# A change to a kernel

A Trainium2 kernel in raw Bass. Each change is traced through the code before it is run; then its result is given, and at the end why.

## The inputs

From the reference program:

~~~python
kernel_name = 'mk_gnn_ffn_d4_gnn_r64_d198d8'
~~~

The reference program's inputs, by name, type and shape:

~~~text
x: float32 [128, 768]
src: int32 [4224]
dst: int32 [4224]
edge_weight: float32 [4224]
L0_gnn_W1: float32 [768, 6144]
L0_gnn_a_src1: float32 [8, 768]
L0_gnn_a_dst1: float32 [8, 768]
L0_gnn_b1: float32 [6144]
L0_gnn_W2: float32 [6144, 768]
L0_gnn_a_src2: float32 [1, 768]
L0_gnn_a_dst2: float32 [1, 768]
L0_gnn_b2: float32 [768]
L0_ffn_v_w: float32 [768]
L0_ffn_v_b: float32 []
L0_ffn_gate_w: float32 [768, 8]
L0_ffn_gate_b: float32 [8]
L0_ffn_w1: float32 [8, 768, 48]
L0_ffn_b1: float32 [8, 48]
L0_ffn_w2: float32 [8, 48, 768]
L0_ffn_b2: float32 [8, 768]
L0_ffn_out_w: float32 [2, 768]
L0_ffn_out_b: float32 [768]
L0_ffn_bk_scale: float32 [768]
L1_gnn_W: float32 [768, 768]
L1_gnn_b: float32 [768]
L1_ffn_Wg: float32 [768, 4]
L1_ffn_bg: float32 [4]
L1_ffn_Wge: float32 [4, 768, 8]
L1_ffn_bge: float32 [4, 8]
L1_ffn_W1: float32 [32, 768, 48]
L1_ffn_b1: float32 [32, 48]
L1_ffn_W2: float32 [32, 48, 768]
L1_ffn_b2: float32 [32, 768]
L2_gnn_Wd: float32 [768, 24]
L2_gnn_bd: float32 [24]
L2_gnn_Wu: float32 [24, 768]
L2_gnn_bu: float32 [768]
L2_gnn_W1: float32 [768, 256]
L2_gnn_b1: float32 [256]
L2_gnn_W2: float32 [256, 768]
L2_gnn_b2: float32 [768]
L2_ffn_w_in: float32 [64, 768]
L2_ffn_g_in: float32 [768]
L2_ffn_w_out: float32 [768, 32]
L2_ffn_g_out: float32 [32]
L3_gnn_W1: float32 [768, 768]
L3_gnn_b1: float32 [768]
L3_gnn_W2: float32 [768, 768]
L3_gnn_b2: float32 [768]
L3_ffn_wq: float32 [768, 768]
L3_ffn_bq: float32 [768]
L3_ffn_wk: float32 [768, 768]
L3_ffn_bk: float32 [768]
L3_ffn_wv: float32 [768, 768]
L3_ffn_bv: float32 [768]
L3_ffn_wo: float32 [768, 768]
L3_ffn_bo: float32 [768]
L3_ffn_ln1_g: float32 [768]
L3_ffn_ln1_b: float32 [768]
L3_ffn_ln2_g: float32 [768]
L3_ffn_ln2_b: float32 [768]
L3_ffn_fc1_w: float32 [48, 768]
L3_ffn_fc1_b: float32 [48]
L3_ffn_fc2_w: float32 [768, 48]
L3_ffn_fc2_b: float32 [768]
L3_ffn_r_ln_g: float32 [768]
L3_ffn_r_ln_b: float32 [768]
L3_ffn_r_in_w: float32 [512, 768]
L3_ffn_r_in_b: float32 [512]
L3_ffn_r_o1_w: float32 [512, 1024]
L3_ffn_r_o1_b: float32 [512]
L3_ffn_r_o2_w: float32 [256, 512]
L3_ffn_r_o2_b: float32 [256]
L3_ffn_r_o3_w: float32 [4, 256]
L3_ffn_r_o3_b: float32 [4]
L3_ffn_lra_down: float32 [3, 256, 768]
L3_ffn_lra_up: float32 [3, 768, 256]
~~~

## The kernel

This version passes the check below. Parts that the changes do not touch are left out, as marked.

~~~python
import concourse.bass as bass
from concourse import mybir
from contextlib import ExitStack
F32 = mybir.dt.float32
BF16 = mybir.dt.bfloat16
I32 = mybir.dt.int32
ALU = mybir.AluOpType
ACT = mybir.ActivationFunctionType
AX = mybir.AxisListType
P = 128
D = 768
C = D // P
# ... lines 13 to 15 left out
EC = EDGES // P
HEADS1 = 8
WIN = 512
# ... lines 19 to 31 left out
BIT = 32
RHD = 512
AH, AD = 12, 64
MLP = 48
HALVES = ((0, WIN), (WIN, D))
EVEN = D // 2
POSITION = [0, 4, 1, 5, 2, 6, 3, 7, 8, 10, 9, 11]
# ... lines 39 to 75 left out
def build(nc, a, out):
    ctx = ExitStack()
    with ctx:
        def sb(name, shape, dt=F32):
            return ctx.enter_context(nc.sbuf_tensor(name, shape, dt))
        def sem(name):
            return ctx.enter_context(nc.semaphore(name))
# ... lines 83 to 86 left out
        xT = sb("xT", [P, C, P])
# ... lines 88 to 90 left out
        g4 = sb("g4", [P, D])
        h1 = sb("h1", [P, 2 * D])
        h2 = sb("h2", [P, 2 * D])
        avec = sb("avec", [P, 2 * D])
# ... lines 95 to 130 left out
        ps = ctx.enter_context(nc.psum_tensor("ps", [P, 8 * WIN], F32))
        def bank(n, w=WIN, off=0, rows_=P):
            return ps[0:rows_, n * WIN + off:n * WIN + off + w]
        def head_psum(par):
            return ps[:, 0:D] if par == 0 else ps[:, WIN + 256:WIN + 256 + D]
        def score_ps(at):
            return ps[:, at * P:(at + 1) * P] if at < 10 else ps[:, (at + 2) * P:(at + 3) * P]
        def hat_at(c):
            return bank(4 + c // 2, P, c % 2 * P) if c < 5 else bank(7, P)
        ident = shiftm[:, P:2 * P]
# ... lines 141 to 146 left out
        state = h2[:, 384:416]
        prod = h2[:, 512:672]
        w_in_q = g2[:, 256:448].bitcast(BF16)
        w_out_q = g3[0:BIT, 256:640].bitcast(BF16)
        bits = h2[:, 0:384].bitcast(BF16)
        bitsT = h2[:, 384:768].bitcast(BF16)
        SMALL = 16 * 7
        S = {}
        def s(name):
            if name not in S:
                S[name] = sem(name)
            return S[name]
# ... lines 159 to 166 left out
        for u, parts in enumerate(UNITS):
# ... lines 168 to 193 left out
        fc2T = h1[:, 0:C * (MLP + 1)]
        lower, upper = slice(0, MLP + 1), slice(64, 64 + MLP + 1)
        woT, wo_mid = h1[:, 512:512 + C * BIT], h1[0:2 * BIT, D:D + EVEN]
        y_two = g1[:, 2 * P:2 * P + 2 * BIT]
        def even(at, n):
            return bank(at + n, EVEN)
# ... lines 200 to 221 left out
        def _(sp):
            def load_avec(h):
                wait(sp, "alpha_ready", h)
                sp.dma_start(avec[:], a["gat_a"][bass.ds(h, 1), :].broadcast_to([P, 2 * D])).then_inc(S["avec_in"], 16)
# ... lines 226 to 271 left out
            for n, (lo, hi) in enumerate(HALVES):
# ... lines 273 to 276 left out
        def _(pool):
            def link(ins):
                chained(pool, "pool_step", ins)
            def inverse_root(k, root=rstd[:], of=var[:], half=mhalf):
                pool.wait_ge(s("var_ready"), k)
                pool.tensor_tensor(root, of, half, ALU.pow).then_inc(s("rstd_ready"), 1)
# ... lines 283 to 290 left out
            pool.tensor_copy(identb[:], ident).then_inc(s("constants"), 1)
# ... lines 292 to 342 left out
            load_row(avec[:], "l1_b1", 2 * D)
# ... lines 344 to 348 left out
            pool.dma_start(g4[0:BIT, :], a["l2_wout"]).then_inc(s("in_wout"), 16)
# ... lines 350 to 356 left out
            load_row(avec[:, 0:D], "l3_b1")
            load_row(avec[:, D:2 * D], "bv")
# ... lines 359 to 368 left out
            load_row(avec[:, 0:D], "bo")
            inverse_root(11)
        @block.scalar
        def _(act):
            def copy(dst, src):
                return nc.scalar.activation(dst, src, ACT.Copy)
            def link(ins):
                chained(act, "act_step", ins)
            def part_T(k):
                for n in (0, 2):
                    act.wait_ge(s("T_ps"), 3 * k - 2 + n)
                    copy(xT[:, 2 * n:2 * n + 2, :], bank(4 + n, 2 * P).rearrange("p (c n) -> p c n", n=P)) \
# ... lines 381 to 388 left out
            def head_rows(h, par):
# ... lines 390 to 393 left out
                copy(h1[:, par * D:(par + 1) * D], head_psum(par)).then_inc(S["h_rows"], 1)
# ... lines 395 to 398 left out
            def head_attnT(h, par):
                wait(act, "attnT_ps", h + 1)
                copy(attnT[:, par, :], bank(7, P, 384)).then_inc(S["attnT_ready"], 1)
# ... lines 402 to 410 left out
            for n, name in enumerate(("dst", "src")):
# ... lines 412 to 431 left out
            copy(h1[:, 0:WIN], bank(4)).then_inc(s("gat2_rows"), 1)
# ... lines 433 to 438 left out
            nc.scalar.activation(h1[:, 0:H0], h1[:, 0:H0], ACT.Gelu_apprx_tanh).then_inc(s("gelu0"), 1)
            act.wait_ge(s("hid0_ps"), 1)
            copy(h1[:, H0:2 * H0], ps[:, 4 * WIN:4 * WIN + H0]).then_inc(s("hid0T"), 1)
            act.wait_ge(s("l2_ps"), 1)
            copy(wuT, bank(6, C * (DOWN + 1))).then_inc(s("l2_copied"), 1)
            act.wait_ge(s("l2_ps"), 2)
            copy(up_first, bank(1, HID2, 0, DOWN + 1)).then_inc(s("l2_copied"), 1)
# ... lines 446 to 451 left out
            def hidden_gelu(g):
                act.wait_ge(s("hid1_ready"), g + 1)
                nc.scalar.activation(h1[:, g * H0:(g + 1) * H0], h1[:, g * H0:(g + 1) * H0], ACT.Gelu) \
                    .then_inc(s("gelu1"), 1)
            def hidden_T(g):
                act.wait_ge(s("hid1_ps"), g + 1)
                copy(h2[:, g * H0:(g + 1) * H0], bank(4 + g % 2, H0)).then_inc(s("hid1T"), 1)
# ... lines 459 to 467 left out
            copy(woT, bank(7, C * BIT)).then_inc(s("early_copied"), 1)
# ... lines 469 to 474 left out
            for t in range(4):
                last = copy(h1[t // 2 * BIT:(t // 2 + 1) * BIT, D + t % 2 * D // 4:D + (t % 2 + 1) * D // 4],
                            ps[t * BIT:(t + 1) * BIT, 3 * WIN:3 * WIN + D // 4])
            last.then_inc(s("early_copied"), 1)
            act.wait_ge(s("l2_ps"), 6)
            copy(g3[:, 0:HID2], bank(2, HID2)).then_inc(s("l2_copied"), 1)
# ... lines 481 to 485 left out
            for n, signal in enumerate(("T_outer_ready", "T_inner_ready", "T_outer_ready")):
                act.wait_ge(s("T_ps"), 16 + n)
                nc.scalar.activation(xT[:, 2 * n:2 * n + 2, :], bank(4 + n, 2 * P).rearrange("p (c n) -> p c n", n=P),
                                     ACT.Copy, scale=-1.0).then_inc(s(signal), 1)
            act.wait_ge(s("mlp_ps"), 1)
            copy(fold_row, bank(7, MLP, 0, 2)).then_inc(s("mlp_copied"), 1)
            act.wait_ge(s("bits_ps"), 1)
            copy(bitsT[:, 0:D // 2], bank(4, D // 4).bitcast(BF16)).then_inc(s("bitsT_ready"), 1)
            act.wait_ge(s("gated"), 1)
            nc.scalar.activation(g1[:, 2 * BIT:3 * BIT], g1[:, BIT:2 * BIT], ACT.Exp, scale=-1.0).then_inc(s("gate_exp"), 1)
            act.wait_ge(s("bits_ps"), 4)
            copy(zT[0:2 * BIT, :], bank(6, P, 2 * P, 2 * BIT)).then_inc(s("early_copied"), 1)
            for n in range(2):
                act.wait_ge(s("early_ps"), 4 + n)
                copy(g1[:, n * EVEN:(n + 1) * EVEN], even(2, n)).then_inc(s("early_copied"), 1)
            act.wait_ge(s("early_ps"), 7)
            nc.scalar.activation(xn[:, EVEN:D], even(2, 1), ACT.Relu).then_inc(s("early_copied"), 1)
            part_T(7)
            act.wait_ge(s("mlp_ps"), 2)
            copy(fold_rows, bank(7, 2 * MLP, 2 * P)).then_inc(s("mlp_copied"), 1)
            for c in range(C):
                nc.scalar.activation(fc1w[:, c, :], fc1w[:, c, :], ACT.Copy, scale=col("ln2_g", c))
            act.wait_ge(s("mlp_ps"), 3)
            copy(fc2T, bank(7, C * (MLP + 1))).then_inc(s("mlp_copied"), 1)
            nc.scalar.activation(cell("scrap"), mhalf[:], ACT.Gelu)
            act.wait_ge(s("xb_ready"), 4)
            act.wait_ge(s("mlp_ps"), 4)
            for part in (lower, upper):
                copy(row1[part, 0:EVEN], ps[part, 2 * WIN:2 * WIN + EVEN]).then_inc(s("mlp_copied"), 1)
            affine_T("zhatT_ps", xT[:].rearrange("p c n -> p (c n)"), "r_ln", "xrT")
            affine_T("zhatT_ps", g1, "ln1", "xaT")
            for f in range(4):
                act.wait_ge(s("rin_ps"), f + 1)
                nc.scalar.activation(h1[:, f * P:(f + 1) * P], bank(f % 2, P), ACT.Gelu, bias=col("r_in_b", f)) \
                    .then_inc(s("eT_ready"), 1)
            for f in range(4):
                act.wait_ge(s("ro1_ps"), f + 1)
                nc.scalar.activation(h1[:, 512 + f * P:512 + (f + 1) * P], bank(6 + f % 2, P), ACT.Gelu,
                                     bias=col("r_o1_b", f)).then_inc(s("h1T_ready"), 1)
            for f in range(2):
                act.wait_ge(s("ro2_ps"), f + 1)
                nc.scalar.activation(h1[:, 1024 + f * P:1024 + (f + 1) * P], bank(f % 2, P), ACT.Gelu,
                                     bias=col("r_o2_b", f)).then_inc(s("h2T_ready"), 1)
            for h in range(AH):
                if h % 4 == 0:
                    act.wait_ge(s("smax"), h // 4 + 1)
                if h == 0:
                    act.wait_ge(s("ro3_ps"), 1)
                nc.scalar.activation(h1[:, h * P:(h + 1) * P], score_ps(h), ACT.Exp,
                                     bias=cell("s_negmax", AH)[:, h:h + 1], scale=AD ** -0.5,
                                     accum_out=cell("s_sum", AH)[:, h:h + 1]).then_inc(s("sexp"), 1)
# ... lines 537 to 546 stand in the diff
                copy(xT[:, 2 * n:2 * n + 2, :], bank((6, 7, 4)[n], 2 * P).rearrange("p (c n) -> p c n", n=P)) \
                    .then_inc(s("T_outer_ready"), 1)
            act.wait_ge(s("mlp_rows"), 1)
            nc.scalar.activation(fold_rows[:, 0:MLP], fold_rows[:, MLP:2 * MLP], ACT.Gelu).then_inc(s("mlp_copied"), 1)
            act.wait_ge(s("mlp_ps"), 6)
            copy(zT[:], bank(5, P, 2 * P)).then_inc(s("mlp_copied"), 1)
            part_T(9)
        @block.vector
        def _(dve):
            def link(ins):
                chained(dve, "dve_step", ins)
            def statistics(n, src):
                lo, hi = HALVES[n]
                nc.vector.bn_stats(stats[:, n, :], src[:, lo:hi]).then_inc(S["dve_step"], 1)
                used["dve_step"] += 1
                if n == 1:
                    dve.wait_ge(S["dve_step"], used["dve_step"])
            def whiten(k):
                link(nc.vector.bn_aggr(mv[:], stats[:].rearrange("p a b -> p (a b)")))
                nc.vector.tensor_scalar(var[:], mv[:, 1:2], LN_EPS, None, ALU.add).then_inc(s("var_ready"), 1)
                dve.wait_ge(s("rstd_ready"), k)
            def normalise(k, dst, src, signal):
                whiten(k)
                for lo, hi in ((0, D // 2), (D // 2, D)):
                    nc.vector.tensor_scalar(dst[:, lo:hi], src[:, lo:hi], mv[:, 0:1], rstd[:], ALU.subtract, ALU.mult) \
                        .then_inc(s(signal), 1)
            def centre(k):
                link(nc.vector.bn_aggr(mv[:], stats[:].rearrange("p a b -> p (a b)")))
                nc.vector.tensor_scalar(var[:], mv[:, 1:2], LN_EPS, None, ALU.add).then_inc(s("var_ready"), 1)
                for lo, hi in ((0, D // 2), (D // 2, D)):
                    nc.vector.tensor_scalar(xn[:, lo:hi], x[:, lo:hi], mv[:, 0:1], None, ALU.subtract) \
                        .then_inc(s("xn_ready"), 1)
            def scaled(dst, product, bias):
                return nc.vector.scalar_tensor_tensor(out=dst, in0=product, scalar=rstd[:], in1=bias, op0=ALU.mult,
                                                      op1=ALU.add)
            def affine_T(name, dst, vectors, signal):
                for value, chunks in ((2, (2, 3)), (4, (5,))):
                    dve.wait_ge(s(name), value)
                    for c in chunks:
                        last = nc.vector.tensor_scalar(dst[:, c * P:(c + 1) * P], hat_at(c), col(vectors + "_g", c),
                                                       col(vectors + "_b", c), ALU.mult, ALU.add)
                    last.then_inc(s(signal + "_inner"), 1)
            def part_T(k):
                dve.wait_ge(s("T_ps"), 3 * k - 1)
                nc.vector.tensor_copy(xT[:, 2:4, :], bank(5, 2 * P).rearrange("p (c n) -> p c n", n=P)) \
                    .then_inc(s("T_inner_ready"), 1)
            dve.wait_ge(S["x_in"], 16)
            for n in range(2):
                statistics(n, x)
# ... lines 596 to 604 left out
            def head_alphas(h, par):
# ... lines 606 to 608 left out
                hp = h1[:, par * D:(par + 1) * D]
                link(nc.vector.tensor_tensor_reduce(g3[:], hp, avec[:, 0:D], 1.0, 0.0, ALU.mult, ALU.add,
                                                    alpha[:, par, 0:1]))
                nc.vector.tensor_tensor_reduce(g4[:], hp, avec[:, D:2 * D], 1.0, 0.0, ALU.mult, ALU.add,
# ... lines 613 to 630 left out
            def head_z(h):
# ... lines 632 to 634 left out
                nc.vector.tensor_tensor(g1[:].rearrange("p (c n) -> p c n", n=P),
                                        ps[:, 6 * WIN:6 * WIN + D].rearrange("p (c n) -> p c n", n=P),
# ... lines 637 to 639 left out
            def head_elu(h, par):
# ... lines 641 to 643 left out
                nc.vector.scalar_tensor_tensor(out=h2[:, par * D:(par + 1) * D], in0=g2[:], scalar=-1.0, in1=g1[:],
# ... lines 645 to 674 left out
            link(nc.vector.tensor_tensor(adj1T[:], count[:], ident, ALU.add))
            half_adjacency(0, adj1T)
            def weigh_edges(n):
                for at in range(20 * n, min(20 * n + 20, 3 * EC)):
                    e, k = at // 3, at % 3
                    last_ = nc.vector.tensor_scalar(oh_src[:, 1 + k, e, :], iotab, idxb[:, 1, e:e + 1], ewb[:, k, e:e + 1],
                                                    ALU.is_equal, ALU.mult)
                last_.then_inc(s("ew_rows"), 1)
# ... lines 683 to 691 left out
            for lv in range(7):
                for d, off in enumerate((P + 2 ** lv, P - 2 ** lv)):
# ... lines 694 to 700 left out
            for k in range(2):
                link(nc.vector.tensor_tensor_reduce(g3[:, 0:WIN], h1[:, 0:WIN], avec[:, k * D:k * D + WIN], 1.0, 0.0, ALU.mult,
                                                    ALU.add, share[:, k:k + 1]))
            dve.wait_ge(S["hprod"], 9)
            for k in range(2):
                link(nc.vector.tensor_tensor_reduce(g3[:, WIN:D], bank(5, D - WIN), avec[:, k * D + WIN:(k + 1) * D], 1.0, 0.0,
                                                    ALU.mult, ALU.add, share[:, 2 + k:3 + k]))
            nc.vector.tensor_tensor(alpha[:, 0, :], share[:, 0:2], share[:, 2:4], ALU.add).then_inc(S["alpha_ready"], 1)
            nc.vector.tensor_copy(h1[:, WIN:D], bank(5, D - WIN)).then_inc(S["h_rows"], 1)
# ... lines 710 to 712 left out
            link(nc.vector.tensor_tensor(adj2T[:], bank(3, P, P), ident, ALU.add))
# ... lines 714 to 716 left out
            def add_residual(k, at, base, worth_each=None):
                for n, (lo, hi) in enumerate(HALVES):
                    dve.wait_ge(s("rows_ps"), 2 * k - 1 + n)
                    part = ps[:, at + lo:at + hi]
# ... lines 721 to 812 left out
            scaled(h1[:, 0:H0], bank(0, H0), row("l0_b1")).then_inc(s("hid0_ready"), 1)
            green_level(3)
            dve.wait_ge(s("gelu0"), 1)
            nc.vector.tensor_tensor(grouped(h1[:, 0:H0], E0, F0), grouped(h1[:, 0:H0], E0, F0),
# ... lines 817 to 825 left out
            for m, (vector, block_, at) in enumerate(((pq[:, 0, :], w_blk, 0), (r_vec, q_blk, 2))):
                nc.vector.tensor_tensor(terms[:, 0:8].rearrange("p (c r) -> p c r", c=2)[:, :, at:at + 2],
# ... lines 828 to 855 left out
            add_residual(2, 2 * WIN, x)
# ... lines 857 to 876 left out
            def hidden_bias(g):
                dve.wait_ge(s("hid1_mm"), g + 1)
                scaled(h1[:, g * H0:(g + 1) * H0], bank(g, H0), avec[:, g * H0:(g + 1) * H0]).then_inc(s("hid1_ready"), 1)
            def hidden_scale(g):
                dve.wait_ge(s("gelu1"), g + 1)
                v = grouped(h1[:, g * H0:(g + 1) * H0], E0, F0)
# ... lines 883 to 899 left out
            nc.vector.tensor_reduce(wabs[0:BIT, 1:2], g4[0:BIT, :], AX.X, ALU.add, apply_absolute_value=True) \
                .then_inc(s("wsum_ready"), 1)
            dve.wait_ge(s("wsum_ps"), 1)
            for n, size in enumerate((2 * BIT * D, BIT * D)):
# ... lines 904 to 909 left out
            link(nc.vector.tensor_scalar(g1[0:BIT, :], g4[0:BIT, :], winv[0:BIT, 1:2], ROUND, ALU.mult, ALU.add))
# ... lines 911 to 936 left out
            def integers(dst, tmp, root, n, parts):
# ... lines 938 to 941 left out
                for first, op0, second, op1 in ((scale, ALU.mult, ROUND, ALU.add), (ROUND, ALU.subtract, 127.0, ALU.min)):
                    base = used["dve_step"]
                    for k, (lo, hi) in enumerate(cuts):
# ... lines 945 to 949 left out
                for k, (lo, hi) in enumerate(cuts):
# ... lines 951 to 975 left out
            bits_y = h2[:, 0:BIT // 2].bitcast(BF16)
# ... lines 977 to 982 left out
            nc.vector.tensor_copy(bitsT[0:BIT, 0:P], ps[0:BIT, 4 * WIN:4 * WIN + P // 2].bitcast(BF16)) \
# ... lines 984 to 986 left out
            nc.vector.tensor_scalar(adj_scaled[:], adj1T[:], rstd[:], None, ALU.mult).then_inc(s("adj_scaled"), 1)
            dve.wait_ge(s("early_ps"), 6)
            nc.vector.tensor_scalar(xn[:, 0:EVEN], even(2, 0), 0.0, None, ALU.max).then_inc(s("node_rows"), 1)
            part_T(7)
            dve.wait_ge(S["xb_ready"], 4)
            add_residual(7, 0, xb)
            link(nc.vector.bn_aggr(mv[:], stats[:].rearrange("p a b -> p (a b)")))
            nc.vector.tensor_scalar(both_var[:, 1:2], mv[:, 1:2], 1.0 + LN_EPS, LN_EPS * LN_EPS, ALU.mult, ALU.add) \
                .then_inc(s("var_ready"), 1)
            nc.vector.tensor_scalar(both_var[:, 0:1], mv[:, 1:2], LN_EPS, None, ALU.add).then_inc(s("var_ready"), 1)
            dve.wait_ge(s("rstd_ready"), 9)
            for lo, hi in ((0, D // 2), (D // 2, D)):
                nc.vector.tensor_scalar(g1[:, lo:hi], x[:, lo:hi], mv[:, 0:1], both_root[:, 1:2], ALU.subtract, ALU.mult) \
                    .then_inc(s("zhat_ready"), 1)
            affine_T("zhatT_ps", xT[:].rearrange("p c n -> p (c n)"), "r_ln", "xrT")
            affine_T("zhatT_ps", g1, "ln1", "xaT")
            link(nc.vector.tensor_scalar(xn[:], x[:], mv[:, 0:1], both_root[:, 0:1], ALU.subtract, ALU.mult))
            def biased_T(dst, ps_at, bias):
                return nc.vector.tensor_tensor(dst.rearrange("p (c n) -> p c n", n=P),
                                               ps[:, ps_at:ps_at + D].rearrange("p (c n) -> p c n", n=P),
                                               bias.unsqueeze(2).broadcast_to([P, C, P]), ALU.add)
            dve.wait_ge(s("eT_ready"), 4)
            gmean = cell("router_mean", 4)
            link(nc.vector.tensor_reduce(gmean, h1[:, 0:512].rearrange("p (f n) -> p f n", n=P)[:, :, 1:P], AX.X, ALU.add))
            nc.vector.tensor_scalar(gmean, gmean, 1.0 / (P - 1), None, ALU.mult).then_inc(s("gmean_ready"), 1)
            dve.wait_ge(s("q_ps"), 1)
            biased_T(g2[:], 2 * WIN, col("bq")).then_inc(s("q_ready"), 1)
            dve.wait_ge(s("k_ps"), 1)
            biased_T(g3[:], 4 * WIN, col("bk")).then_inc(s("k_ready"), 1)
            dve.wait_ge(s("ro3_ps"), 1)
            lg, bit, nbit, sel = cell("router_logits", 4), cell("bits", 2), cell("not_bits", 2), cell("selected", 3)
            link(nc.vector.tensor_tensor(lg, bank(5, 4, 256), row("r_o3_b"), ALU.add))
            link(nc.vector.tensor_tensor(bit, lg[:, 1:4:2], lg[:, 0:4:2], ALU.is_gt))
            link(nc.vector.memset(bit[0:1, :], 1.0))
            link(nc.vector.tensor_scalar(nbit, bit, -1.0, 1.0, ALU.mult, ALU.add))
            link(nc.vector.tensor_tensor(sel[:, 0:1], nbit[:, 0:1], nbit[:, 1:2], ALU.mult))
            link(nc.vector.tensor_tensor(sel[:, 1:2], nbit[:, 0:1], bit[:, 1:2], ALU.mult))
            nc.vector.tensor_tensor(sel[:, 2:3], bit[:, 0:1], nbit[:, 1:2], ALU.mult).then_inc(s("router_done"), 1)
            negmax, total = cell("s_negmax", AH), cell("s_sum", AH)
            for g in range(3):
                dve.wait_ge(s("s_ps"), g + 1)
                m = negmax[:, 4 * g:4 * g + 4]
                sc = bank(g).rearrange("p (h n) -> p h n", n=P)
                if g == 2:
                    sc = ps[:, 2 * WIN:4 * WIN].rearrange("p (b h n) -> p b h n", b=2, n=P)[:, :, 0:2, :]
                link(nc.vector.tensor_reduce(m, sc, AX.X, ALU.max, negate=True))
                nc.vector.tensor_scalar(m, m, AD ** -0.5, None, ALU.mult).then_inc(s("smax"), 1)
            for g in range(3):
                dve.wait_ge(s("sexp"), 4 * g + 4)
                link(nc.vector.reciprocal(total[:, 4 * g:4 * g + 4], total[:, 4 * g:4 * g + 4]))
# ... lines 1037 to 1052 stand in the diff
                                               scalar=bit[:, 0:1], in1=g3[:, lo:hi], op0=ALU.mult, op1=ALU.add) \
                    .then_inc(s("h_res"), 1)
                dve.wait_ge(s("h_res"), n + 1)
                statistics(n, g1)
            link(nc.vector.bn_aggr(mv[:], stats[:].rearrange("p a b -> p (a b)")))
            nc.vector.tensor_scalar(var[:], mv[:, 1:2], LN_EPS, None, ALU.add).then_inc(s("var_ready"), 1)
            dve.wait_ge(s("T_ps"), 23)
            nc.vector.tensor_copy(xT[:, 2:4, :], bank(7, 2 * P).rearrange("p (c n) -> p c n", n=P)) \
                .then_inc(s("T_inner_ready"), 1)
            shift = cell("mean_share")
            dve.wait_ge(s("rstd_ready"), 10)
            link(nc.vector.tensor_scalar(shift, mv[:, 0:1], rstd[:], -1.0, ALU.mult, ALU.mult))
            dve.wait_ge(s("mlp_copied"), 2)
            link(nc.vector.scalar_tensor_tensor(out=fold_rows[:, MLP:2 * MLP], in0=fold_rows[:, 0:MLP], scalar=shift,
                                                in1=fold_rows[:, MLP:2 * MLP], op0=ALU.mult, op1=ALU.add))
            dve.wait_ge(s("mlp_ps"), 5)
            nc.vector.scalar_tensor_tensor(out=fold_rows[:, MLP:2 * MLP], in0=bank(5, MLP), scalar=rstd[:],
                                           in1=fold_rows[:, MLP:2 * MLP], op0=ALU.mult, op1=ALU.add) \
                .then_inc(s("mlp_rows"), 1)
            link(nc.vector.tensor_copy(mlp, bit[:, 1:2].broadcast_to([P, P])))
            dve.wait_ge(s("mlp_copied"), 6)
            nc.vector.tensor_scalar(mlp.rearrange("p (a b) -> p a b", b=64)[:, :, 0:MLP],
                                    fold_rows[:, 0:MLP].unsqueeze(1).broadcast_to([P, 2, MLP]), bit[:, 1:2], None, ALU.mult) \
                .then_inc(s("mlp_rows"), 1)
            link(nc.vector.tensor_tensor(xb[:], x[:], g1[:], ALU.add))
            for k, lo, hi in ((0, 0, 256), (1, 256, EVEN), (1, EVEN, 512), (2, 512, D)):
                n = lo // EVEN
                if lo % EVEN == 0:
                    dve.wait_ge(s("rank_ps"), 1 + n)
                nc.vector.tensor_scalar(g4[:, lo:hi], even(2, n)[:, lo - n * EVEN:hi - n * EVEN], sel[:, k:k + 1], None,
                                        ALU.mult).then_inc(s("rank_rows"), 1)
            part_T(9)
            for n in range(2):
                dve.wait_ge(s("mlp_ps"), 7 + n)
                link(nc.vector.tensor_tensor(xb[:, n * EVEN:(n + 1) * EVEN], even(0, n), xb[:, n * EVEN:(n + 1) * EVEN],
                                             ALU.add))
            for n, (lo, hi) in enumerate(HALVES):
                dve.wait_ge(s("final_ps"), n + 1)
                nc.vector.tensor_tensor(xb[:, lo:hi], ps[:, 2 * WIN + lo:2 * WIN + hi], xb[:, lo:hi], ALU.add) \
                    .then_inc(s("result_ready"), 1)
        @block.tensor
        def _(pe):
            mm, tr = nc.tensor.matmul, nc.tensor.transpose
            def stay_warm(n, spare=7):
                some = shiftm[:].bitcast(BF16)
                for _ in range(n):
                    mm(bank(spare), some[:, 0:P], some[:, 0:WIN], start=True, stop=True)
            def warm_until(n, name, value):
                stay_warm(n)
# ... lines 1102 to 1104 left out
            def transpose_rows(src, name, before):
                for c in range(C):
                    if c in before:
                        pe.wait_ge(s(name), before[c])
                    last = tr(T_at(c), src[:, c * P:(c + 1) * P], ident)
# ... lines 1110 to 1118 left out
            def transpose_hats(src, name, signal):
                for c in range(C):
                    if c % 3 == 0:
                        pe.wait_ge(s(name), 1 + c // 3)
                    last = tr(hat_at(c), src[:, c * P:(c + 1) * P], ident)
# ... lines 1124 to 1132 left out
            def turn_fc2():
                pe.wait_ge(s("in_fc2"), 32)
                pe.wait_ge(s("mlp_copied"), 2)
                for c in range(C):
                    last_ = tr(bank(7, MLP + 1, c * (MLP + 1)), row0[lower, c * P:(c + 1) * P],
                               ident[0:MLP + 1, 0:MLP + 1])
                last_.then_inc(s("mlp_ps"), 1)
            def product(k, u, name, at, signal, between=None):
                wait_unit(pe, u)
                w = unit(u, name, "p (c n) -> p c n", c=C)
                for lo, hi in HALVES:
                    if between is not None and lo > 0:
                        between()
                    for c in range(C):
                        if lo == 0:
                            wait_T(k, c)
                        last = mm(ps[:, at + lo:at + hi], xT[:, c, :], w[:, c, lo:hi], start=(c == 0), stop=(c == C - 1))
                    last.then_inc(s(signal), 1)
            def head_product(n, par, in_value, after_first=None, halfway=None):
# ... lines 1152 to 1155 left out
                at = 0 if par == 0 else WIN + 256
                parts = ((0, WIN), (WIN, D)) if par == 0 else ((256, D), (0, 256))
                for lo, hi in parts:
# ... lines 1159 to 1162 left out
                    for c in range(C):
                        if c == 3 and lo == parts[0][0] and halfway is not None:
                            halfway()
                        last = mm(ps[:, at + lo:at + hi], xT[:, c, :], w[:, c, lo:hi], start=(c == 0), stop=(c == C - 1))
                return last
            def score_row(h, par):
# ... lines 1169 to 1171 left out
                mm(bank(7, P, 256), alpha[:, par, 0:1].broadcast_to([P, P]), ident, start=True, stop=True) \
                    .then_inc(s("score_row_ps"), 1)
            def turn_attention(h):
                wait(pe, "attn_ready", h + 1)
                wait(pe, "attnT_ready", h)
                tr(bank(7, P, 384), att[:, 1, :], ident).then_inc(S["attnT_ps"], 1)
            def aggregate_head(h, par):
# ... lines 1179 to 1181 left out
                for c in range(C):
                    last = mm(ps[:, 6 * WIN + c * P:6 * WIN + (c + 1) * P], h1[:, par * D + c * P:par * D + (c + 1) * P],
                              attnT[:, par, :], start=True, stop=True)
                last.then_inc(S["agg_ready"], 1)
            def head_second(n, par, in_value, chunks=range(C)):
# ... lines 1187 to 1190 left out
                for c in chunks:
                    for lo, hi in HALVES:
                        last = mm(ps[:, 4 * WIN + lo:4 * WIN + hi], h2[:, par * D + c * P:par * D + (c + 1) * P],
# ... lines 1194 to 1199 left out
            def turn_adjacency(n, adjT):
                pe.wait_ge(s("adj_half"), n + 1)
                tr(bank(3, P), adjT[:], ident).then_inc(s("adj_ps"), 1)
# ... lines 1203 to 1211 left out
            for c in range(C):
                wait_T(1, c)
                pe.wait_ge(S[first_chunk(c)], 16)
                for lo, hi in HALVES:
                    last = mm(ps[:, lo:hi], xT[:, c, :], w[:, c, lo:hi], start=(c == 0), stop=(c == C - 1))
            last.then_inc(S["hprod"], 1)
            def count_edges():
                pe.wait_ge(s("onehots"), 2)
                for e in range(EC):
                    last_ = mm(bank(3, P), oh_dst[:, e, :], oh_src[:, 0, e, :], start=(e == 0), stop=(e == EC - 1))
                last_.then_inc(s("counted"), 1)
# ... lines 1223 to 1243 left out
            for (lo, hi), signal in zip(HALVES, ("gat2_first", "hprod")):
                for c in range(C):
                    last = mm(ps[:, 4 * WIN + lo:4 * WIN + hi], h2[:, D + c * P:D + (c + 1) * P], w[:, c, lo:hi],
# ... lines 1247 to 1254 left out
            for lo, hi in HALVES:
                mm(ps[:, lo:hi], attnT[:, 0, :], h1[:, lo:hi], start=True, stop=True).then_inc(s("rows_ps"), 1)
# ... lines 1257 to 1262 left out
            def hidden_first(c):
                return mm(bank(0, H0), xT[:, c, :], w[:, c, :], start=(c == 0), stop=(c == C - 1))
            for c in range(C):
                wait_T(2, c)
                last = mm(bank(7, E0 + 1), xT[:, c, :], gatew[:, c * (E0 + 1):(c + 1) * (E0 + 1)],
# ... lines 1268 to 1272 left out
            def shift_green(lv):
                pe.wait_ge(s("green_state"), lv + 1)
                for d, off in enumerate((P - 2 ** lv, P + 2 ** lv)):
# ... lines 1276 to 1286 left out
            for c in range(3):
                last = tr(ps[:, 4 * WIN + c * P:4 * WIN + (c + 1) * P], h1[:, c * P:(c + 1) * P], ident)
# ... lines 1289 to 1294 left out
            for c in range(3):
                for lo, hi in HALVES:
                    last = mm(ps[:, 2 * WIN + lo:2 * WIN + hi], h1[:, H0 + c * P:H0 + (c + 1) * P], w[:, c, lo:hi],
# ... lines 1298 to 1302 left out
            tr(bank(7, P, 0, 11), comb[:, 0:11], ident).then_inc(s("combT_ps"), 1)
            wait_unit(pe, U_L2)
            w = unit(U_L2, "l2_wu")
            for c in range(C):
                last = tr(bank(6, DOWN + 1, c * (DOWN + 1)), w[:, c * P:(c + 1) * P], ident[0:DOWN + 1, 0:DOWN + 1])
# ... lines 1308 to 1310 left out
            for lo, hi in HALVES:
                mm(ps[:, 2 * WIN + lo:2 * WIN + hi], combT[:], g3[:, lo:hi], start=False, stop=True) \
# ... lines 1313 to 1328 left out
            for c in range(C):
                wait_T(4, c)
                last = mm(bank(7, n36), xT[:, c, :], gatew1[:, c * n36:(c + 1) * n36], start=(c == 0), stop=(c == C - 1))
            last.then_inc(s("gate_ps"), 1)
            def hidden(g):
# ... lines 1334 to 1337 left out
                for c in range(C):
                    last_ = mm(bank(g, H0), xT[:, c, :], weights[:, c, lo:lo + H0], start=(c == 0), stop=(c == C - 1))
                last_.then_inc(s("hid1_mm"), 1)
            def turn_hidden(g):
# ... lines 1342 to 1344 left out
                for c in range(3):
                    last_ = tr(bank(4 + g % 2, P, c * P), h1[:, g * H0 + c * P:g * H0 + (c + 1) * P], ident)
                last_.then_inc(s("hid1_ps"), 1)
            def hidden_out(g):
# ... lines 1349 to 1352 left out
                for lo, hi in HALVES:
                    for c in range(3):
                        last_ = mm(ps[:, lo:hi], h2[:, g * H0 + c * P:g * H0 + (c + 1) * P],
                                   weights[:, 3 * (g % 2) + c, lo:hi], start=False, stop=(g == 3 and c == 2))
                    if g == 3:
                        last_.then_inc(s("rows_ps"), 1)
                return last_
# ... lines 1360 to 1362 left out
            tr(bank(7, P, 0, 32), comb[:, 0:32], ident).then_inc(s("combT_ps"), 1)
# ... lines 1364 to 1369 left out
            for lo, hi in HALVES:
                mm(ps[:, lo:hi], combT[0:32, :], g1[0:32, lo:hi], start=True, stop=False)
# ... lines 1372 to 1382 left out
            for c in range(C):
                last = tr(bank(7, BIT, c * BIT), g1[0:BIT, c * P:(c + 1) * P], ident[0:BIT, 0:BIT])
# ... lines 1385 to 1390 left out
            for c in range(C):
                for t in range(4):
                    last = mm(ps[t * BIT:(t + 1) * BIT, 3 * WIN:3 * WIN + quarter], woT[:, c * BIT:(c + 1) * BIT],
                              w[:, c, t * quarter:(t + 1) * quarter], start=(c == 0), stop=(c == C - 1),
                              tile_position=(0, t * BIT))
# ... lines 1396 to 1399 left out
            for c in range(C):
                wait_T(5, c)
                last = mm(bank(7, P, 0, DOWN), w[:, c, :], xT[:, c, :], start=(c == 0), stop=(c == C - 1))
            last.then_inc(s("l2_ps"), 1)
            w = unit(U_L2, "l2_w1", "p (c n) -> p c n", c=C)
            for c in range(C):
                mm(bank(0, HID2), xT[:, c, :], w[:, c, :], start=(c == 0), stop=False)
            mm(bank(1, HID2), ident, row("l2_b1"), start=True, stop=False)
# ... lines 1408 to 1420 left out
            for lo, hi in HALVES:
                for c in range(2):
                    last = mm(ps[:, lo:hi], g3[:, c * P:(c + 1) * P], w[:, c, lo:hi], start=(c == 0), stop=(c == 1))
# ... lines 1424 to 1434 left out
            def early(n, chunks):
                for c in chunks:
                    if n == 0:
                        wait_T(6, c)
                    last_ = mm(even(2, n), xT[:, c, :], w[:, c, n * EVEN:(n + 1) * EVEN], start=(c == 0), stop=False)
                return last_
            early(0, range(0, 4))
            pe.wait_ge(s("constants"), 2)
            for c in range(C):
                if c % 3 == 0:
                    pe.wait_ge(s("bits_ready"), 1 + c // 3)
                last = tr(bank(4 + c // 3, P // 2, c % 3 * P // 2).bitcast(BF16), bits[:, c * P:(c + 1) * P], identb[:])
# ... lines 1447 to 1458 left out
            tr(ps[0:BIT, 4 * WIN:4 * WIN + P // 2].bitcast(BF16), h2[:, 0:BIT // 2].bitcast(BF16), identb[:]) \
                .then_inc(s("bits_ps"), 1)
            pe.wait_ge(s("bits_ready"), 4)
            tr(bank(6, P, 2 * P, 2 * BIT), y_two, ident).then_inc(s("bits_ps"), 1)
            pe.wait_ge(s("bitsT_ready"), 3)
            for lo, hi in HALVES:
                mm(ps[:, lo:hi], bitsT[0:BIT, 0:P], w_out_q[:, lo:hi], start=True, stop=True).then_inc(s("rows_ps"), 1)
            pe.wait_ge(s("early_copied"), 5)
            for n in range(2):
                mm(even(2, n), zT[n * BIT:(n + 1) * BIT, :], wo_mid[n * BIT:(n + 1) * BIT, :], start=False, stop=True,
                   tile_position=(n * BIT, 0)).then_inc(s("early_ps"), 1)
# ... lines 1470 to 1472 left out
            for n in range(2):
                pe.wait_ge(s("early_copied"), 6 + n)
                mm(even(2, n), ident, avec[:, n * EVEN:(n + 1) * EVEN], start=True, stop=False)
# ... lines 1476 to 1479 left out
            mm(bank(7, MLP, 2 * P), ident[0:2, 0:1].broadcast_to([2, P]), fold_row, start=True, stop=True)
            mm(bank(7, MLP, 2 * P + MLP), ident[0:2, 1:2].broadcast_to([2, P]), fold_row, start=True, stop=False)
            mm(bank(7, MLP, 2 * P + MLP), bias1[0:MLP, 1:2].broadcast_to([MLP, P]), ident[0:MLP, 0:MLP], start=False,
# ... lines 1483 to 1495 left out
            def join_mlp(chunks):
                for c in chunks:
                    for n, part in enumerate((lower, upper)):
                        last_ = mm(ps[part, 2 * WIN:2 * WIN + EVEN], fc2T[:, c * (MLP + 1):(c + 1) * (MLP + 1)],
                                   w[:, c, n * EVEN:(n + 1) * EVEN], start=(c == 0), stop=(c == C - 1),
                                   tile_position=(0, 64 * n))
                return last_
            join_mlp(range(0, 4))
            def product_T(weights, first_bank, outs, operand, signal, emptied=None, ready=None):
                chunks = weights.shape[1]
                for o in range(outs):
                    if emptied is not None and o >= 2:
                        pe.wait_ge(s(emptied), o - 1)
                    to = ps[:, first_bank * WIN + o * P:first_bank * WIN + (o + 1) * P]
                    if emptied is not None:
                        to = bank(first_bank + o % 2, P)
                    for c in range(chunks):
                        if o == 0 and ready is not None:
                            ready(c)
                        last_ = mm(to, weights[:, c, o * P:(o + 1) * P], operand(c), start=(c == 0), stop=(c == chunks - 1))
                    if emptied is not None or o == outs - 1:
                        last_.then_inc(s(signal), 1)
            def affine_ready(name, c):
                if c in (0, 4):
                    pe.wait_ge(s(name + "_outer"), 1 + c // 4)
                if c in (2, 5):
                    pe.wait_ge(s(name + "_inner"), c // 2)
            transpose_hats(g1, "zhat_ready", "zhatT_ps")
            join_mlp(range(4, C)).then_inc(s("mlp_ps"), 1)
            wait_unit(pe, U_RIN)
            product_T(unit(U_RIN, "r_in", "p (c n) -> p c n", c=C), 0, 4, lambda c: xT[:, c, :], "rin_ps", emptied="eT_ready",
                      ready=lambda c: affine_ready("xrT", c))
            wait_unit(pe, U_Q)
            for c in range(C):
                affine_ready("xaT", c)
            pe.wait_ge(s("mlp_copied"), 5)
            product_T(unit(U_Q, "wq", "p (c n) -> p c n", c=C), 2, C, lambda c: g1[:, c * P:(c + 1) * P], "q_ps")
            wait_unit(pe, U_RO1)
            pe.wait_ge(s("gmean_ready"), 1)
            gmean = cell("router_mean", 4)
            def node_or_mean(c):
                return h1[:, c * P:(c + 1) * P] if c < 4 else gmean[:, c - 4:c - 3].broadcast_to([P, P])
            product_T(unit(U_RO1, "r_o1", "p (c n) -> p c n", c=8), 6, 4, node_or_mean, "ro1_ps", emptied="h1T_ready")
            wait_unit(pe, U_K)
            product_T(unit(U_K, "wk", "p (c n) -> p c n", c=C), 4, C, lambda c: g1[:, c * P:(c + 1) * P], "k_ps")
            pe.wait_ge(s("h1T_ready"), 4)
            product_T(unit(U_RIN, "r_o2", "p (c n) -> p c n", c=4), 0, 2,
                      lambda c: h1[:, 512 + c * P:512 + (c + 1) * P], "ro2_ps", emptied="h2T_ready")
            def scores():
                pe.wait_ge(s("h2T_ready"), 2)
                w3 = unit(U_RIN, "r_o3", "p (c n) -> p c n", c=2)
                for c in range(2):
                    last = mm(bank(5, 4, 256), h1[:, 1024 + c * P:1024 + (c + 1) * P], w3[:, c, :], start=(c == 0), stop=(c == 1))
                last.then_inc(s("ro3_ps"), 1)
                pe.wait_ge(s("q_ready"), 1)
                for h in range(AH):
                    r0, c = (h % 2) * AD, h // 2
                    last = mm(score_ps(POSITION[h]), g2[r0:r0 + AD, c * P:(c + 1) * P], g3[r0:r0 + AD, c * P:(c + 1) * P],
# ... lines 1554 to 1559 stand in the diff
            for lo, hi in HALVES:
                for c in range(C):
                    last = mm(ps[:, 6 * WIN + lo:6 * WIN + hi], g1[:, c * P:(c + 1) * P], w[:, c, lo:hi],
# ... lines 1563 to 1591 stand in the diff
                if c % 4 == 0:
                    pe.wait_ge(s("h_res"), 1 + c // 4)
                last = tr(bank((6, 7, 4)[c // 2], P, c % 2 * P), g1[:, c * P:(c + 1) * P], ident)
                if c % 2:
                    last.then_inc(s("T_ps"), 1)
            w = unit(U_DOWN, "down", "p (c n) -> p c n", c=C)
            for n in range(2):
                for c in range(C):
                    if n == 0:
                        wait_T(8, c)
                    if n == 0 and c == 4:
                        for k in range(C):
                            last = mm(bank(5, MLP), xT[:, k, :], fc1w[:, k, :], start=(k == 0), stop=(k == C - 1))
                        last.then_inc(s("mlp_ps"), 1)
                    if n == 1 and c == 4:
                        pe.wait_ge(s("mlp_rows"), 2)
                        tr(bank(5, P, 2 * P), mlp, ident).then_inc(s("mlp_ps"), 1)
                    mm(even(2, n), xT[:, c, :], w[:, c, n * EVEN:(n + 1) * EVEN], start=(c == 0), stop=False)
            pe.wait_ge(s("mlp_copied"), 7)
            for n, part in enumerate((lower, upper)):
                mm(even(2, n), zT[part, :], row1[part, 0:EVEN], start=False, stop=True, tile_position=(64 * n, 0)) \
                    .then_inc(s("rank_ps"), 1)
            for n, part in enumerate((lower, upper)):
                mm(even(0, n), zT[part, :], row0[part, n * EVEN:(n + 1) * EVEN], start=True, stop=True,
                   tile_position=(64 * n, 0)).then_inc(s("mlp_ps"), 1)
            transpose_rows(g4, "rank_rows", {0: 1, 2: 2, 3: 3, 4: 4})
            product(9, U_UP, "up", 2 * WIN, "final_ps")
def chunked(np, w):
    k, n = w.shape
    return np.ascontiguousarray(w.reshape(k // P, P, n).transpose(1, 0, 2).reshape(P, k // P * n))
def lay_out(np, i):
    a = {"x": i["x"], "edge_weight": i["edge_weight"].reshape(P, EC)}
    a["src"], a["dst"] = i["src"].reshape(P, EC), i["dst"].reshape(P, EC)
    a["gat_w1"] = i["L0_gnn_W1"].reshape(C, P, HEADS1, D).transpose(2, 1, 0, 3).reshape(HEADS1, P, UNIT)
    a["gat_w2"] = i["L0_gnn_W2"].reshape(HEADS1, C, P, D).transpose(0, 2, 1, 3).reshape(HEADS1, P, UNIT)
    a["gat_a"] = np.concatenate([np.concatenate([i["L0_gnn_a_src1"], i["L0_gnn_a_src2"]]),
                                 np.concatenate([i["L0_gnn_a_dst1"], i["L0_gnn_a_dst2"]])], axis=1)
    a["gat_b2"] = i["L0_gnn_b2"]
    a["gatew"] = chunked(np, np.concatenate([i["L0_ffn_gate_w"], i["L0_ffn_v_w"][:, None]], axis=1))
    a["l0_w1"] = chunked(np, i["L0_ffn_w1"].transpose(1, 0, 2).reshape(D, H0))
    a["l0_w2"] = chunked(np, i["L0_ffn_w2"].reshape(H0, D))
    a["l0_tail"] = np.concatenate([i["L0_ffn_b2"], i["L0_ffn_out_w"], i["L0_ffn_out_b"][None]])
    a["bk_scale"] = i["L0_ffn_bk_scale"]
    a["l1_w"] = chunked(np, i["L1_gnn_W"])
    a["l1_b"] = i["L1_gnn_b"]
    a["gatew1"] = chunked(np, np.concatenate([i["L1_ffn_Wg"], i["L1_ffn_Wge"].transpose(1, 0, 2).reshape(D, G1N * E1N)],
                                             axis=1))
    w1 = i["L1_ffn_W1"].transpose(1, 0, 2).reshape(D, H1N)
    a["l1f_w1a"], a["l1f_w1b"] = chunked(np, w1[:, :D]), chunked(np, w1[:, D:])
# ... lines 1641 to 1681 left out
~~~

## The check

Each version is built for the chip and then run in the instruction-level simulator with its race detector on. The run must end, and the outputs must be finite and agree with the reference within bounds. A version can fail by a data race, a semaphore race, a deadlock, NaN or inf, wrong values, a read of memory that it has not written, or a refusal by the build. The simulator fills memory that was never written with NaN and refuses most reads of bytes that still belong to an earlier tile.

## Change 1, to the kernel above

~~~diff
--- before.py
+++ after.py
@@ -537,10 +537,10 @@
             for g in range(3):
                 act.wait_ge(s("pT_ps"), g + 1)
                 copy(h2[:, g * 512:(g + 1) * 512], bank((4, 5, 3)[g])).then_inc(s("pT_ready"), 1)
-            o_ps = ps[:, 0:AH * P].rearrange("p (c b n) -> p c b n", b=2, n=P)
-            for n, (lo, hi) in enumerate(((0, 4), (4, C))):
+            for n, lo in enumerate((0, 4)):
                 act.wait_ge(s("oT_ps"), n + 1)
-                copy(xT[0:AD, lo:hi, :], o_ps[0:AD, lo:hi, 0, :]).then_inc(s("o_even_ready"), 1)
+                copy(xT[:, lo:lo + 2, :], ps[:, lo * P:(lo + 2) * P].rearrange("p (c n) -> p c n", n=P)) \
+                    .then_inc(s("o_outer_ready"), 1)
             nc.scalar.activation(cell("scrap"), mhalf[:], ACT.Gelu)
             for n in (0, 2):
                 act.wait_ge(s("T_ps"), 22 + n)
@@ -1037,16 +1037,21 @@
                 v = h1[:, 512 * g:512 * g + 512].rearrange("p (h n) -> p h n", n=P)
                 nc.vector.tensor_tensor(v, v, total[:, 4 * g:4 * g + 4].unsqueeze(2).broadcast_to([P, 4, P]), ALU.mult) \
                     .then_inc(s("p_ready"), 1)
-            dve.wait_ge(s("v_ps"), 1)
+            def heads_values(n):
+                lo, hi = HALVES[n]
+                dve.wait_ge(s("v_ps"), n + 1)
+                nc.vector.tensor_tensor(g4[:, lo:hi], ps[:, 6 * WIN + lo:6 * WIN + hi], avec[:, D + lo:D + hi], ALU.add) \
+                    .then_inc(s("v_ready"), 1)
             dve.wait_ge(s("in_bv"), 16)
-            nc.vector.tensor_tensor(g4[:], ps[:, 6 * WIN:6 * WIN + D], avec[:, D:2 * D], ALU.add).then_inc(s("v_ready"), 1)
+            heads_values(0)
             dve.wait_ge(s("in_bo"), 16)
+            dve.wait_ge(s("s_ps"), 3)
             link(nc.vector.scalar_tensor_tensor(out=g3[:], in0=avec[:, 0:D], scalar=bit[:, 0:1], in1=xn[:], op0=ALU.mult,
                                                 op1=ALU.add))
-            o_ps = ps[:, 0:AH * P].rearrange("p (c b n) -> p c b n", b=2, n=P)
-            for n, (lo, hi) in enumerate(((0, 4), (4, C))):
-                dve.wait_ge(s("oT_ps"), n + 1)
-                nc.vector.tensor_copy(xT[AD:P, lo:hi, :], o_ps[AD:P, lo:hi, 1, :]).then_inc(s("o_odd_ready"), 1)
+            heads_values(1)
+            dve.wait_ge(s("oT_ps"), 1)
+            nc.vector.tensor_copy(xT[:, 2:4, :], ps[:, 2 * P:4 * P].rearrange("p (c n) -> p c n", n=P)) \
+                .then_inc(s("o_inner_ready"), 1)
             for n, (lo, hi) in enumerate(HALVES):
                 dve.wait_ge(s("wo_ps"), n + 1)
                 nc.vector.scalar_tensor_tensor(out=g1[:, lo:hi], in0=ps[:, 4 * WIN + lo:4 * WIN + hi],
@@ -1554,6 +1559,11 @@
                               start=True, stop=True)
                     if h in (6, 7, 11):
                         last.then_inc(s("s_ps"), 1)
+            def turn_probabilities(g):
+                pe.wait_ge(s("p_ready"), g + 1)
+                for h in range(4):
+                    last_ = tr(bank((4, 5, 3)[g], P, h * P), h1[:, (4 * g + h) * P:(4 * g + h + 1) * P], ident)
+                last_.then_inc(s("pT_ps"), 1)
             wait_unit(pe, U_V)
             pe.wait_ge(s("k_ready"), 1)
             w = unit(U_V, "wv", "p (c n) -> p c n", c=C)
@@ -1563,29 +1573,37 @@
                               start=(c == 0), stop=(c == C - 1))
                     if lo == 0 and c == 0:
                         scores()
-            last.then_inc(s("v_ps"), 1)
-            pT_banks = (4, 5, 3)
-            for g in range(3):
-                pe.wait_ge(s("p_ready"), g + 1)
-                for h in range(4):
-                    last = tr(bank(pT_banks[g], P, h * P), h1[:, (4 * g + h) * P:(4 * g + h + 1) * P], ident)
-                last.then_inc(s("pT_ps"), 1)
+                    if lo > 0 and c == 2:
+                        turn_probabilities(1)
+                last.then_inc(s("v_ps"), 1)
+                if lo == 0:
+                    turn_probabilities(0)
+            turn_probabilities(2)
+            def heads_out(c):
+                for half in range(2):
+                    at = POSITION[2 * c + half]
+                    last_ = mm(ps[half * AD:(half + 1) * AD, c * P:(c + 1) * P],
+                               g4[:, c * P + half * AD:c * P + (half + 1) * AD], h2[:, at * P:(at + 1) * P],
+                               start=True, stop=True, tile_position=(0, half * AD))
+                return last_
             pe.wait_ge(s("v_ready"), 1)
-            for at in range(AH):
-                h = POSITION.index(at)
-                if at % 4 == 0:
-                    pe.wait_ge(s("pT_ready"), at // 4 + 1)
-                last = mm(ps[:, h * P:(h + 1) * P], g4[:, (h // 2) * P:(h // 2 + 1) * P], h2[:, at * P:(at + 1) * P],
-                          start=True, stop=True)
-                if at in (7, 11):
-                    last.then_inc(s("oT_ps"), 1)
+            pe.wait_ge(s("pT_ready"), 2)
+            for c in range(4):
+                last = heads_out(c)
+            last.then_inc(s("oT_ps"), 1)
+            pe.wait_ge(s("v_ready"), 2)
+            pe.wait_ge(s("pT_ready"), 3)
+            for c in range(4, C):
+                last = heads_out(c)
+            last.then_inc(s("oT_ps"), 1)
             wait_unit(pe, U_O)
             w = unit(U_O, "wo", "p (c n) -> p c n", c=C)
             for lo, hi in HALVES:
                 for c in range(C):
                     if lo == 0 and c in (0, 4):
-                        pe.wait_ge(s("o_even_ready"), 1 + c // 4)
-                        pe.wait_ge(s("o_odd_ready"), 1 + c // 4)
+                        pe.wait_ge(s("o_outer_ready"), 1 + c // 4)
+                    if lo == 0 and c == 2:
+                        pe.wait_ge(s("o_inner_ready"), 1)
                     last = mm(ps[:, 4 * WIN + lo:4 * WIN + hi], xT[:, c, :], w[:, c, lo:hi], start=(c == 0), stop=(c == C - 1))
                 last.then_inc(s("wo_ps"), 1)
             for c in range(C):
~~~

### Trace

1. The hunks, in order.
- Hunk 1 (ScalarE): the copy of head outputs becomes a 128-partition copy of `ps[:, lo*P:(lo+2)*P]` into `xT[:, lo:lo+2, :]` for `lo` = 0, 4. New semaphore `o_outer_ready`; waits on `oT_ps` 1, 2.
- Hunk 2 (VectorE): the value bias add is split in two halves (`v_ps` 1, 2; `v_ready` 1, 2; banks 6, 7; `g4`). A wait `s_ps` 3 is added. One copy of `ps[:, 2P:4P]` into `xT[:, 2:4, :]` after `oT_ps` 1, signalling `o_inner_ready`.
- Hunk 3 (TensorE): `turn_probabilities(g)` is defined (`p_ready`, `pT_ps`, banks 4, 5, 3, `h1`).
- Hunk 4 (TensorE): the turns are interleaved with the value product, `v_ps` is incremented per half, `heads_out(c)` writes column tiles of 64 partitions into banks 0 and 1, and the `wo` product waits on the new semaphores.

2. New TensorE order, run by hand. Half `lo=0`: `c=0` matmul into `ps[:, 3072:3584]` (bank 6), `scores()`, `c=1..5`, `v_ps`=1, `turn_probabilities(0)` into bank 4. Half `lo=512`: `c=0,1,2` into `ps[:, 3584:3840]` (bank 7), `turn_probabilities(1)` into bank 5, `c=3,4,5`, `v_ps`=2, `turn_probabilities(2)` into bank 3. Do the transposes disturb an open accumulation? The open group is in bank 7 and the transpose inside it goes to bank 5, so its bits survive.

3. Is `last.then_inc(s("v_ps"), 1)` attached to the right matmul? `turn_probabilities` assigns `last_`, and `scores` has its own local `last`. The increment sits on the `c=5` matmul of each half.

4. Deadlock? `turn_probabilities(0)` needs `p_ready` 1, which needs `sexp` 4, `smax` 1, `s_ps` 1 and `ro3_ps` 1, all produced in `scores()` earlier in the TensorE stream. ScalarE issues all 12 exps before waiting on `pT_ps`; VectorE issues all three `p_ready` before waiting on `v_ps`. `v_ready` 1 needs `v_ps` 1; `v_ready` 2 needs `v_ps` 2, which needs `p_ready` 2. Every wait points backwards; no cycle forms.

5. Earlier transposes against earlier readers. Bank 4 and 5 held K, read by `biased_T(g3[:], 4 * WIN, ...)`; TensorE passes `pe.wait_ge(s("k_ready"), 1)` first. Bank 5 also holds the router logits, read by a `link`ed VectorE op that completes before the `smax` ops, hence before `p_ready`. Bank 3 holds scores at 10, 11 (`score_ps` columns 1536 to 1792); `turn_probabilities(2)` waits `p_ready` 3, behind `sexp` 12. Bank 7 first write in half 2 comes after `h1T_ready` 4. These are ordered.

6. `heads_values(0)` reads bank 6 after `v_ps` 1 while TensorE writes banks 4, 7, 5, 3: different banks. `heads_values(1)` reads `ps[:, 3584:3840]` after `v_ps` 2. The write of `g3[:]` is behind the new `s_ps` 3; with increments at `h` = 6, 7, 11 and in-order matmuls, the value 3 covers the last score read of `g3`.

7. Values and legality of `heads_out`. `c=0`: half 0 has `at=POSITION[0]=0`, half 1 `at=POSITION[1]=4`. `c=3`: `at`=3, 7. `c=4`: 8, 10. `c=5`: 9, 11. So `c`<4 needs `h2[:, 0:1024]` (`pT_ready` 2) and `g4[:, 0:512]` (`v_ready` 1); `c`=4, 5 need `pT_ready` 3 and `v_ready` 2. Those are the printed waits. Head `2c+half` uses `g4` columns `c*128+half*64`, which is `64*h`, and lands on partitions `half*64`, matching `tile_position=(0, half * AD)`. The Trainium skill, "TensorE: Matmul & The Clock Gate", requires the column position to equal the output's start partition, which holds. Each matmul has `start=True, stop=True`, so cleared bits harm nothing.

8. `heads_out` writes against the score readers. Banks 0 and 1 held scores 0 to 7. The first batch is behind `pT_ready` 2, thus `p_ready` 2, thus `sexp` 8; the VectorE max reductions precede `smax`. Ordered.

9. Banks of the outputs. `c`=0..3 write columns 0 to 512: bank 0. `c`=4, 5 write columns 512 to 768: bank 1. ScalarE `n=1` reads `ps[:, 512:768]` after `oT_ps` 2, alone on bank 1, since later TensorE work goes to banks 4 and 5. TensorE's second batch in bank 1 runs beside readers of bank 0, a different bank.

10. Readers of bank 0. ScalarE: `act.wait_ge(s("oT_ps"), n + 1)` with `n=0`, then `copy(xT[:, 0:2, :], ps[:, 0:256])`, 128 partitions. VectorE: `dve.wait_ge(s("oT_ps"), 1)`, then `tensor_copy(xT[:, 2:4, :], ps[:, 2 * P:4 * P])`, columns 256 to 512, 128 partitions. Both ranges lie in bank 0 and cover all four quadrants. Does anything order the two? ScalarE before it waits only on `pT_ps` 3; VectorE before it waits on `v_ps` 2, `in_bo`, `s_ps`. Neither waits on `o_outer_ready` or `o_inner_ready`; only TensorE does. The same increment releases both.

11. The old code split these reads by partition: ScalarE `o_ps[0:AD, ...]`, VectorE `o_ps[AD:P, ...]`, quadrants 0, 1 against 2, 3. The `part_T` pattern splits by bank (4 and 6 against 5). The Trainium skill, "PSUM — Partial Sum Buffer", states that two engines on one bank and quadrant at once raise a collision error, ScalarE read against VectorE read included and at disjoint columns too, while different quadrants run clean. The new split is by column only, so the two reads are an unordered pair on bank 0.

12. Remaining places. The `wo` product: `c=0` waits `o_outer_ready` 1 (chunks 0, 1), `c=2` waits `o_inner_ready` 1 (chunks 2, 3), `c=4` waits `o_outer_ready` 2 (chunks 4, 5). Its writes to bank 4 and 5 follow `pT_ready` 3. The `xT` writes follow the router product that last read it, through `oT_ps`. The counts of `T_ps`, `wo_ps` and `h_res` are untouched. The lines that create semaphores ahead of the blocks are left out; the new names go through `s(name)` as the old ones did.

13. Weighing. No cycle, no ambiguous count and no value error was found. The one fault is the pair of steps 10 and 11: it has no ordering on any schedule, and both reads start from the same increment. The doubt is whether the race detector counts two reads of one bank as a conflict, which the Trainium skill does not say. The forecast is a failure by a PSUM bank conflict on bank 0 after `oT_ps` reaches 1.

Verdict before the run: it fails with a data race (chance of passing: 17 in 100).

### Result

The version failed with a data race.

~~~text
PsumBankConflict: PSUM bank conflict (core 0): Activation READ(ps) and the earlier DVE READ(ps) both use PSUM bank 0, partitions 0-31, and nothing orders them: the earlier instruction is DVE instruction #525 and engine Activation is only synchronized with DVE instructions through #522.
Prior Instruction I-1441 : DVE TensorCopy wait:S[oT_ps]>=1 out=[dt.float32@xT_set+256:[[768, 128], [1, 256]]] in=[dt.float32@ps_set+256:[[4096, 128], [1, 256]]]  update:S[o_inner_ready]++1
Current Instruction I-508 : ACT Activation wait:S[oT_ps]>=1 out=[dt.float32@xT_set:[[768, 128], [1, 256]]] in=[dt.float32@ps_set:[[4096, 128], [1, 256]], 0, 1, 0] func=ActivationFunctionType.Copy  update:S[o_outer_ready]++1
~~~

## Trying a fix

Steps 10 and 11 found it: ACT I-508 (`ps` columns 0 to 255) and DVE I-1441 (offset 256) are both released by `oT_ps` 1. A repair can order these bank 0 reads; waiting on `o_outer_ready` 1 at VectorE keeps the split. No other printed pair shows the slip.

~~~diff
--- before.py
+++ after.py
@@ -1050,5 +1050,5 @@
                                                 op1=ALU.add))
             heads_values(1)
-            dve.wait_ge(s("oT_ps"), 1)
+            dve.wait_ge(s("o_outer_ready"), 1)
             nc.vector.tensor_copy(xT[:, 2:4, :], ps[:, 2 * P:4 * P].rearrange("p (c n) -> p c n", n=P)) \
                 .then_inc(s("o_inner_ready"), 1)
~~~

VectorE now reads bank 0 only after ScalarE's first copy, which itself waited for `oT_ps` 1, so the product is still covered. ScalarE's second copy reads bank 1. The second `o_outer_ready` increment follows the first on ScalarE, so the wait for 1 stays unambiguous. ScalarE does not wait for `o_inner_ready`, so no cycle forms. The remaining risk is a later conflict that the stop at this message hid; the printed lines show none. Chance of passing: 89 in 100.

The patched version passed the check.

The run confirms that ordering the two reads of bank 0 clears the conflict, and the check found no second fault behind it; the patched version was not run on a chip. The patch cures the fault. It gives up the overlap of ScalarE's first copy with VectorE's copy, while the latter may still run beside ScalarE's second copy in bank 1. The 128-partition copies, the column tiles and the interleaved turns stay.

## Why change 1 failed

The deciding rule is in the Trainium skill, "PSUM — Partial Sum Buffer": two engines must not use one bank and quadrant at once, two reads at disjoint columns included. The original kernel also had both engines on one bank, protected by the split into partitions `0:AD` and `AD:P`. By that page a chip would be harmed when the reads overlap: a collision error and mostly wrong read data (not run).

The trace in hindsight. Steps 10 and 11 decided it, and they hold. Step 4 is loose where it says that `sexp` 4, `smax` 1, `s_ps` 1 and `ro3_ps` 1 are all produced in `scores()`: `scores()` raises only `s_ps` and `ro3_ps`, while VectorE raises `smax` and ScalarE raises `sexp`; the finding of no deadlock stands. The result settles the doubt of step 13: the check counts two unordered reads of one bank and quadrant as a conflict. Step 6 credited the new `s_ps` 3 wait; it repeats `dve.wait_ge(s("s_ps"), g + 1)` at `g` = 2, so it adds no order, and the patched version keeps it. Step 9 is loose where it says that later TensorE work goes to banks 4 and 5: `mm(even(0, n), ...)` later writes banks 0 and 1, but TensorE has by then waited for `o_outer_ready` 2 and `o_inner_ready` 1, so its finding stands. Step 5 rested on `chained`, behind `link`, which is left out.

To carry over. When a change redistributes PSUM accesses among TensorE, ScalarE and VectorE, compute the bank and quadrants of every two accesses on different engines that nothing orders, reads included. A split by columns inside one bank does not separate them; different banks, different quadrants or a wait between the two accesses does.
